# A change to a kernel

A Trainium2 kernel in raw Bass. Each change is traced through the code before it is run; then its result is given, and at the end why.

## The inputs

From the reference program:

~~~python
kernel_name = 'mk_decoder_postln_d2_seqx_r4_b11fa6'
~~~

The reference program's inputs, by name, type and shape:

~~~text
x: float32 [8, 512, 256]
ctx_1024: float32 [8, 512, 256]
mask_BxSxS2_bk1: bool [8, 512, 512]
L0_attn_norm_weight: float32 [256]
L0_attn_router_w: float32 [8, 256]
L0_attn_router_b: float32 [8]
L0_attn_w_hg: float32 [8, 512, 256]
L0_attn_w_out: float32 [8, 256, 256]
L0_xattn_Wq: float32 [256, 256]
L0_xattn_bq: float32 [256]
L0_xattn_Wk: float32 [256, 256]
L0_xattn_bk: float32 [256]
L0_xattn_Wv: float32 [256, 256]
L0_xattn_bv: float32 [256]
L0_xattn_Wo: float32 [256, 256]
L0_xattn_bo: float32 [256]
L0_ffn_Wr: float32 [256, 8]
L0_ffn_norm_w: float32 [8, 256]
L0_ffn_Wg: float32 [8, 256, 512]
L0_ffn_Wu: float32 [8, 256, 512]
L0_ffn_Wd: float32 [8, 512, 256]
L0_ffn_f_norm: float32 [256]
L0_ffn_fWg: float32 [256, 128]
L0_ffn_fWu: float32 [256, 128]
L0_ffn_fWd: float32 [128, 256]
L1_attn_Wq: float32 [256, 64]
L1_attn_Wk: float32 [256, 64]
L1_attn_Wv: float32 [256, 64]
L1_attn_Wo: float32 [64, 256]
L1_attn_bo: float32 [256]
L1_attn_Wg: float32 [256, 1]
L1_attn_bg: float32 [1]
L1_attn_decay_param: float32 [1]
L1_xattn_Wq: float32 [256, 256]
L1_xattn_bq: float32 [256]
L1_xattn_Wk: float32 [256, 256]
L1_xattn_bk: float32 [256]
L1_xattn_Wv: float32 [256, 256]
L1_xattn_bv: float32 [256]
L1_xattn_Wo: float32 [256, 256]
L1_xattn_bo: float32 [256]
L1_ffn_gate_w: float32 [256, 8]
L1_ffn_gate_b: float32 [8]
L1_ffn_expert_w: float32 [8, 256, 256]
L1_ffn_expert_b: float32 [8, 256]
~~~

## The kernel

This version passes the check below. Parts that the changes do not touch are left out, as marked.

~~~python
import math
from contextlib import ExitStack
import concourse.bass as bass
from concourse import mybir
F32 = mybir.dt.float32
BF16 = mybir.dt.bfloat16
U8 = mybir.dt.uint8
U32 = mybir.dt.uint32
ALU = mybir.AluOpType
ACT = mybir.ActivationFunctionType
AX = mybir.AxisListType
P = 128
B = 8
S = 512
D = 256
T = S // P
DH = D // P
# ... lines 18 to 25 left out
    def sb(self, name, shape, dt=F32):
        return self.ctx.enter_context(self.nc.sbuf_tensor(f"{self.stage}_{name}", shape, dt))
# ... lines 28 to 34 left out
def apart(eng, past):
    eng.sem_inc(past, 1)
def wait(eng, sem, count):
    if not isinstance(count, int) or count > 0:
        eng.wait_ge(sem, count)
# ... lines 40 to 54 left out
def stage_front(nc, a, late):
# ... lines 56 to 59 left out
    with ExitStack() as ctx:
# ... lines 61 to 71 left out
        ident = r.sb("ident", [P, P])
        small = r.sb("small", [P, 3 * B * T])
        ssq, msq = (small[:, i * B * T:(i + 1) * B * T].rearrange("p (b t) -> p b t", t=T) for i in range(2))
        st6, mv = r.sb("st6", [P, T, 6]), r.sb("mv", [P, T, 2])
# ... lines 76 to 96 left out
        x_in, v = ([late[:, 5888 + (2 * i + u) * 1024:5888 + (2 * i + u + 1) * 1024].rearrange("p (t d) -> p t d", d=D)
# ... lines 98 to 103 left out
        ps_t, ps_h, ps_g = (r.ps(n, [P, DH, S]) for n in ("ps_t", "ps_h", "ps_g"))
# ... lines 105 to 117 left out
        xn_up, t_up, xnT_up, hg_up, sig_up, g_up, val_up, h_up, o_up, z_up, steps, var_up, rstd_up, x1_up = (r.sem(n) for n in
            ("xn_up", "t_up", "xnT_up", "hg_up", "sig_up", "g_up", "val_up", "h_up", "o_up", "z_up", "steps", "var_up", "rstd_up", "x1_up"))
# ... lines 120 to 127 left out
        def _(sp):
# ... lines 129 to 142 left out
            def rows(b):
                sp.wait_ge(x1_st[b % 2], 16 * (b // 2 + 1))
                wait(sp, pt_up, b - 1)
                sp.dma_start(x_in[b % 2], tok(a["x1"][b])).then_inc(x_in_ld[b % 2], 16)
# ... lines 147 to 184 left out
        def _(pool):
            pool.memset(mhalf, -0.5).then_inc(const_up, 1)
            pool.memset(ident[:, :], 0.0).then_inc(const_up, 1)
            pool.memset(sel, 1.0).then_inc(const_up, 1)
            pool.wait_ge(const_up, 3)
            pool.affine_select(out=ident[:, :], in_=ident[:, :], compare_op=ALU.not_equal, fill=1.0, base=0,
# ... lines 191 to 205 left out
        def _(act):
            def turned(b):
                act.wait_ge(t_up, b + 1)
                wait(act, hg_up, b - 1)
                for k in range(DH):
                    ins = act.activation(xnT[b % 2][:, k, :], ps_t[:, k, :], ACT.Copy, scale=nw[:, k:k + 1])
                ins.then_inc(xnT_up, 1)
            def sigmoids(b):
# ... lines 214 to 217 left out
                act.activation(keep[b % 2], ps_g[:, :, :], ACT.Sigmoid, scale=-1.0).then_inc(sig_up, 1)
            def rows_turned(b):
                act.wait_ge(pt_up, b + 1)
                wait(act, q_up, b - 1)
                act.activation(xT[b % 2], ps_t[:, :, :], ACT.Copy).then_inc(xT_up, 1)
            def high(b, n):
# ... lines 224 to 226 left out
                for h_ in range(DH):
                    kw = dict(scale=SC, bias=bqs[:, h_:h_ + 1]) if n == 0 else dict(bias=bk[:, h_:h_ + 1])
# ... lines 229 to 264 left out
        def _(dve):
            def normalize(b):
                dve.wait_ge(inv_up, b + 1)
                wait(dve, t_up, b - 1)
# ... lines 269 to 296 left out
            def variance(b):
                dve.wait_ge(steps, 2 * b + 1)
                apart(dve, past_dve)
                for t in range(T):
                    ins = dve.bn_aggr(mv[:, t, :], st6[:, t, :])
                ins.then_inc(steps, 1)
                dve.wait_ge(steps, 2 * b + 2)
                dve.tensor_scalar(ve, mv[:, :, 1], 1e-5, None, ALU.add).then_inc(var_up, 1)
            def finish(b):
                dve.wait_ge(rstd_up, b + 1)
                wait(dve, x1_st[b % 2], 16 * (b // 2))
                for t in range(T):
                    ins = dve.tensor_scalar(x1[b % 2][:, t, :], z[:, t, :], mv[:, t, 0:1], rstd[:, t:t + 1], ALU.subtract, ALU.mult)
                ins.then_inc(x1_up, 1)
            def rest(b, n):
                dve.wait_ge(high_up, 2 * b + 2 - n)
                dve.tensor_tensor(full[n][b % 2], full[n][b % 2], parts[n][b % 2][:, 0, :, :], ALU.subtract).then_inc(rest_up, 1)
            def low(b, n):
                dve.wait_ge(mid_up, 2 * b + 2 - n)
                dve.tensor_tensor(parts[n][b % 2][:, 2, :, :], full[n][b % 2], parts[n][b % 2][:, 1, :, :], ALU.subtract).then_inc(low_up, 1)
# ... lines 317 to 322 left out
            dve.tensor_reduce(mask, ident[:, :].rearrange("p (e k) -> p k e", e=E), AX.X, ALU.add).then_inc(soft_v, 1)
# ... lines 324 to 354 left out
            for b in range(B + 1):
# ... lines 356 to 369 left out
                if b >= 1:
                    finish(b - 1)
# ... lines 372 to 379 left out
        def _(pe):
            def turn(b):
                pe.wait_ge(xn_up, b + 1)
                wait(pe, xnT_up, b)
                for k in range(DH):
                    for t in range(T):
                        ins = pe.transpose(ps_t[:, k, t * P:(t + 1) * P], xn[b % 2][:, t, k * P:(k + 1) * P], ident[:, :])
                ins.then_inc(t_up, 1)
# ... lines 388 to 408 left out
            def turn_rows(b):
# ... lines 410 to 413 left out
                for k in range(DH):
                    for t in range(T):
                        ins = pe.transpose(ps_t[:, k, t * P:(t + 1) * P], x_in[b % 2][:, t, k * P:(k + 1) * P], ident[:, :])
# ... lines 417 to 448 left out
            for k in range(DH):
                ins = pe.transpose(ps_mean[:, k, :], mean[:, k * P:(k + 1) * P], ident[0:B, 0:B])
# ... lines 451 to 457 left out
            pe.transpose(ps_small[0:E, 1, 0:B], pr[:, :], ident[0:B, 0:B]).then_inc(soft_t, 1)
# ... lines 459 to 495 left out
class Later:
    def __init__(self, nc, ctx, room):
        sb = self.carve(room)
        self.ident, self.mhalf = sb([P, P]), sb([P, T])
# ... lines 500 to 508 left out
        self.bq, self.bk, self.bv = (sb([P, DH]) for _ in range(3))
        self.bqw, self.bvw = sb([P, DH, P]), sb([P, DH, P])
        self.g_bias, self.cq_w, self.cq_b = sb([P, DH]), sb([P, DH, 2]), sb([P, 1])
        self.v_bias, self.bo = sb([P, D]), sb([P, D])
        self.ew, self.eb = sb([P, DH, E, D]), sb([E, D])
        self.gw, self.gb = sb([P, DH, E]), sb([P, E])
    def carve(self, room):
        at = [0]
        def sb(shape):
            n = math.prod(shape[1:])
            piece = room[0:shape[0], at[0]:at[0] + n]
            at[0] += n
            if len(shape) == 3:
                return piece.rearrange("p (a b) -> p a b", b=shape[2])
            if len(shape) == 4:
                return piece.rearrange("p (a b c) -> p a b c", b=shape[2], c=shape[3])
            return piece
        return sb
    def experts(self, room):
        sb = self.carve(room)
        self.wg, self.wu = ([sb([P, DH, F]) for _ in range(2)] for _ in range(2))
        self.wd, self.nw = [sb([P, F // P, D]) for _ in range(2)], [sb([P, DH]) for _ in range(2)]
    def load_expert(self, sp, a, m, done):
        e, w = m % E, m % 2
        sp.dma_start(self.wg[w][:, :, :], a["L0_ffn_Wg"][e].rearrange("(h p) f -> p h f", p=P)).then_inc(done, 16)
        sp.dma_start(self.wu[w][:, :, :], a["L0_ffn_Wu"][e].rearrange("(h p) f -> p h f", p=P)).then_inc(done, 16)
        sp.dma_start(self.wd[w][:, :, :], a["L0_ffn_Wd"][e].rearrange("(h p) n -> p h n", p=P)).then_inc(done, 16)
        sp.dma_start(self.nw[w][:, :], a["L0_ffn_norm_wP"][e]).then_inc(done, 16)
def stage_attend_route(nc, a, route_w, route_i, route_s, early, late, k):
    HU = H0 // 2
    N = B * H0
    NP = 4
    DROP = S - int(S * 0.9)
    ROUNDS = -(-DROP // 8)
# ... lines 543 to 554 stand in the diff
        vm = r.sb("vm", [P, T, 2, QH, 2 * DK])
        oT = r.sb("oT", [P, 2, S])
        wo = r.sb("wo", [P, 2, D])
        bo = r.sb("bo", [P, D])
# ... lines 559 to 573 stand in the diff
        sel = r.sb("sel", [P, T + 1, E], BF16)
        lg, ex, pos, place, ap_, far, half, one, two = (r.sb(n, [P, T, E]) for n in
            ("lg", "ex", "pos", "place", "ap", "far", "half", "one", "two"))
        pr, rep = r.sb("pr", [P, T, 2 * E]), r.sb("rep", [P, T, 2 * E])
        t8 = r.sb("t8", [P, T, 8])
        mx, sm, rs, top, tot, wab, wcd, ovf, nov = (small[:, 13 + i, :] for i in range(9))
        pf = r.sb("pf", [P, 2, T])
        pi = [r.sb(f"pi{u}", [P, 2, T], U32) for u in range(2)]
        fT = [probs[j // 2][:, 2 * (j % 2):2 * (j % 2) + 2, :] for j in range(4)]
        act_f = [probs[2][:, u, :] for u in range(2)]
        fw = probs[2][:, 2, :].rearrange("p (i h f) -> p i h f", h=DH, f=FF)
        fwd = probs[2][:, 3, 0:D]
        turned = [early[:, (16 + i) * 2 * DH * P:(17 + i) * 2 * DH * P].rearrange("p (h t q) -> p h t q", h=DH, q=P) for i in range(3)]
        fo = [probs[3][:, 2 * u:2 * u + 2, :].rearrange("p j (t d) -> p (j t) d", d=D) for u in range(2)]
        ps_s = [r.ps(f"ps_s{j}", [P, 2, S]) for j in range(2)]
        ps_t = [r.ps(f"ps_t{j}", [P, S]) for j in range(2)]
        ps_v = r.ps("ps_v", [P, S])
        ps_m = r.ps("ps_m", [P, S])
        ps_x = ps_m[:, :].rearrange("p (h t q) -> p h t q", h=DH, q=P)
        ps_x7 = ps_v[:, :].rearrange("p (h t q) -> p h t q", h=DH, q=P)
        ps_l = ps_m[:, 0:2 * E].rearrange("p (t e) -> p t e", e=E)
        ps_p = ps_m[:, 0:(T + 1) * E].rearrange("p (t e) -> p t e", e=E)
        c_ld, const_up, pad_up = r.sem("c_ld"), r.sem("const_up"), r.sem("pad_up")
        past_dve, past_pool, past_pe = (r.sem(n) for n in ("past_dve", "past_pool", "past_pe"))
        qk_ld, v_ld = [r.sem(f"qk_ld{u}") for u in range(2)], r.sem("v_ld")
        x_ld, x2_st = [r.sem(f"x_ld{u}") for u in range(2)], [r.sem(f"x2_st{u}") for u in range(2)]
        s_up, max_up, exp_up, rinv_up, norm_up, t_up = (r.sem(n) for n in
            ("s_up", "max_up", "exp_up", "rinv_up", "norm_up", "t_up"))
        copied = [r.sem(f"copied{t}") for t in range(T)]
        sums_up, left_up, kept_up, vm_up, first_up, vals_up, oT_up, y_up, add_up = (r.sem(n) for n in
            ("sums_up", "left_up", "kept_up", "vm_up", "first_up", "vals_up", "oT_up", "y_up", "add_up"))
        pick, found, xb_up, ln, scale_up, root_up, rms_up, fin_up = (r.sem(n) for n in
            ("pick", "found", "xb_up", "ln", "scale_up", "root_up", "rms_up", "fin_up"))
        xt_up, xsT_up, xT_st, lg_up, lg_v, soft_v, soft_s, link_v, sel_up, pos_up, pos_v, ind_up = (r.sem(n) for n in
            ("xt_up", "xsT_up", "xT_st", "lg_up", "lg_v", "soft_v", "soft_s", "link_v", "sel_up", "pos_up", "pos_v", "ind_up"))
        sent = [r.sem(f"sent{u}") for u in range(2)]
        fn_ld, fn_up, fn_st, f_ld, fT_ld = r.sem("fn_ld"), r.sem("fn_up"), r.sem("fn_st"), r.sem("f_ld"), [r.sem(f"fT_ld{j}") for j in range(4)]
# ... lines 611 to 614 left out
        def place_of(n):
            return n // H0, n // HU % 2, n % HU, n // HU
        def copy_tile(eng, n, t):
            h, m = n % HU, n - 2
            if not 0 <= m < N or ((h, t) in BY_VECTOR) != (eng is nc.vector):
                return
            g, hp = m // HU, m % HU
            if hp % QH == 0:
                wait(eng, first_up if hp < QH else vals_up, g - 1)
            eng.wait_ge(t_up, 4 * m + t + 1)
            dst, src, out = probT[g % 2][:, hp, t, :], ps_t[t % 2][:, :], colsum[g % 2][:, t, hp:hp + 1]
# ... lines 626 to 633 left out
        def _(sp):
# ... lines 635 to 641 left out
            def rows(b):
# ... lines 643 to 645 left out
                sp.dma_start(x_in[b % 2][:, :, :], tok(a["x1"][b])).then_inc(x_ld[b % 2], 16)
            def store_rows(b):
                sp.wait_ge(fin_up, b + 1)
                sp.dma_start(tok(a["x2"][b]), x_in[b % 2][:, :, :]).then_inc(x2_st[b % 2], 16)
            def store_turned(b, i, src):
                sp.wait_ge(xsT_up, 2 * b + i + 1)
                sp.dma_start(a["xT"][b, :, :, 2 * i * P:2 * (i + 1) * P], src[:, :, :, :].rearrange("p h t q -> p h (t q)")).then_inc(xT_st, 16)
            def load_turned(c):
                sp.wait_ge(xT_st, 32 * c + 32)
# ... lines 655 to 660 left out
            for i, n in enumerate(("fWg", "fWu")):
                sp.dma_start(xsT[:, i, :, :], a[f"L0_ffn_{n}"].rearrange("(h p) f -> p h f", p=P)).then_inc(fn_ld, 16)
# ... lines 663 to 667 left out
            for b in range(B):
# ... lines 669 to 674 left out
                if b == 0:
                    sp.wait_ge(fn_up, 2 * DH)
                    sp.dma_start(a["fw"], xsT[:, :, :, :].rearrange("p i h f -> p (i h f)")).then_inc(fn_st, 16)
                if b >= 2:
                    store_turned(b - 2, 0, xsT)
                    store_turned(b - 2, 1, xsT)
# ... lines 681 to 687 left out
            sp.wait_ge(t_up, 4 * N)
            sp.wait_ge(fn_st, 16)
# ... lines 690 to 697 left out
            store_turned(B - 2, 0, xsT)
# ... lines 699 to 737 left out
        @block.gpsimd
        def _(pool):
            pool.memset(sel[:, T, :], 0.0).then_inc(pad_up, 1)
            pool.memset(pr[:, :, :], -1.0).then_inc(pad_up, 1)
            pool.memset(carry[:, :], 0.0).then_inc(pad_up, 1)
            pool.memset(mhalf[:, :], -0.5).then_inc(const_up, 1)
            pool.memset(ident[:, :], 0.0).then_inc(const_up, 1)
            pool.memset(probs[3][:, 0, 0:P], 1.0).then_inc(const_up, 1)
            pool.memset(ones[:, :], 1.0).then_inc(const_up, 1)
            pool.iota(base_i[:, :], pattern=[[S, E]], base=1, channel_multiplier=0).then_inc(const_up, 1)
            pool.wait_ge(const_up, 5)
            pool.affine_select(out=ident[:, :], in_=ident[:, :], compare_op=ALU.not_equal, fill=1.0, base=0,
                               pattern=[[-1, P]], channel_multiplier=1).then_inc(const_up, 1)
            pool.affine_select(out=probs[3][:, 0, 0:P], in_=probs[3][:, 0, 0:P], compare_op=ALU.is_gt, fill=0.0, base=0,
                               pattern=[[1, P]], channel_multiplier=-1).then_inc(const_up, 1)
            pool.tensor_copy(base[:, :], base_i[:, :]).then_inc(const_up, 1)
            pool.wait_ge(const_up, 8)
            pool.tensor_copy(before[:, :], probs[3][:, 0, 0:P]).then_inc(const_up, 1)
            pool.memset(vm[:, :, :, :, :], 0.0).then_inc(pad_up, 1)
            def scatter(b, i):
                n, t = i // T, i % T
                if i == 0:
                    pool.wait_ge(ind_up, b + 1)
                    pool.wait_ge(fin_up, b + 1)
                    apart(pool, past_pool)
                pool.indirect_dma_start(out=a["buf"], out_offset=bass.IndirectOffsetOnAxis(ap=pi[b % 2][:, n, t:t + 1], axis=0),
                                        in_=x_in[b % 2][:, t, :], in_offset=None, bounds_check=E * CAP - 1,
                                        oob_is_err=False).then_inc(sent[b % 2], 16)
            def root(b):
                pool.wait_ge(ln, 3 * b + 3)
                pool.tensor_tensor(scale[:, :], ve[:, :], mhalf[:, :], ALU.pow).then_inc(scale_up, 1)
            def mean_square(b):
                pool.tensor_tensor(rstd[:, :], vr[:, :], mhalf[:, :], ALU.pow).then_inc(root_up, 1)
                pool.wait_ge(scale_up, b + 1)
# ... lines 772 to 783 stand in the diff
                    pool.wait_ge(c_ld, 48)
                pool.wait_ge(x_ld[b % 2], 16 * (b // 2 + 1))
                x = x_in[b % 2]
                pool.tensor_tensor(x[:, :, :], x[:, :, :], row(bo[:, :]).to_broadcast([P, T, D]), ALU.add).then_inc(xb_up, 1)
            for n in range(LAST):
                b, u, h, g = place_of(n)
                if b >= 2 and (u, h) == (0, 1):
                    root(b - 2)
                if n < N:
                    normalize(n)
                if n == 5:
                    pool.wait_ge(fn_ld, 48)
                    for i in range(2):
# ... lines 797 to 802 stand in the diff
                c, i = (n - 2) // H0 - 3, (n - 2) % H0
                if c >= 0 and i < 2 * T:
                    scatter(c, i)
            for i in range(2 * T):
                scatter(B - 3, i)
            add_bias(B - 1)
            pool.wait_ge(vals_up, 2 * B)
            for w in (k.m_wq[:, :, :], k.m_wk[:, :, :], k.m_wv[:, :, :], k.m_wo[:, :]):
                pool.memset(w, 0.0).then_inc(k_pad, 1)
            pool.memset(k.gv[:, :, :], 0.0)
# ... lines 813 to 818 stand in the diff
            pool.memset(k.masked[:, :], MASKED)
            pool.memset(k.mhalf[:, :], -0.5)
            pool.tensor_copy(k.ident[:, :], ident[:, :])
            pool.iota(k.age_i[:, :], pattern=[[1, 1]], base=0, channel_multiplier=-1).then_inc(k_pad, 1)
            pool.wait_ge(k_pad, 5)
            pool.tensor_copy(k.age[:, :], k.age_i[:, :])
            for i in range(2 * T):
                scatter(B - 1, i)
            pool.wait_ge(k_ld, 16 * 35)
            pool.tensor_copy(k.bqw[:, :, :], col(k.bq[:, :]).to_broadcast([P, DH, P]))
            pool.tensor_copy(k.bvw[:, :, :], col(k.bv[:, :]).to_broadcast([P, DH, P]))
        @block.scalar
        def _(act):
            def exponentials(n, j):
                if n >= N:
                    return
                if j == 0:
                    wait(act, t_up, 4 * (n - NP + 1))
                act.wait_ge(max_up, 2 * n + j + 1)
                if n == NP - 1 and j == 0:
                    act.wait_ge(const_up, 9)
                for t in (2 * j, 2 * j + 1):
                    ins = act.activation(probs[n % NP][:, t, :], ps_s[j][:, t % 2, :], ACT.Exp,
                                         bias=nmax[n % 2][:, t:t + 1], accum_out=rsum[n % 2][:, t:t + 1])
                ins.then_inc(exp_up, 1)
            def turned_rows(b, i, dst, src):
                act.wait_ge(xt_up, 2 * b + i + 1)
# ... lines 846 to 851 stand in the diff
            def softmax(b):
                act.wait_ge(soft_v, b + 1)
                act.activation(ex[:, :, :], lg[:, :, :], ACT.Exp).then_inc(soft_s, 1)
# ... lines 855 to 860 stand in the diff
                wait(act, f_up, c - 1)
                act.activation(act_f[c % 2], ps_s[c % 2][:, 0, :], ACT.Gelu).then_inc(gelu_up, 1)
            def fallback(c):
                act.wait_ge(f_up, c + 1)
                wait(act, fo_st[c % 2], 16 * (c // 2))
                for j in range(2):
                    ins = act.activation(fo[c % 2][:, 2 * j:2 * j + 2, :], ps_t[j][:, :].rearrange("p (t d) -> p t d", d=D), ACT.Copy)
                ins.then_inc(fo_up, 1)
            act.wait_ge(const_up, 1)
            act.activation(warm[:, :], mhalf[:, 0:1], ACT.Exp)
            for n in range(LAST):
                b, u, h, g = place_of(n)
                copy_tile(act, n, 0)
                if h == 6 and g >= 2:
                    turned_output(g - 2)
                exponentials(n, 0)
                copy_tile(act, n, 1)
                copy_tile(act, n, 2)
                exponentials(n, 1)
                copy_tile(act, n, 3)
                if b >= 2:
                    if (u, h) in ((0, 4), (0, 6)):
                        turned_rows(b - 2, h // 2 - 2, xsT, ps_x)
                    if (u, h) == (1, 0):
                        softmax(b - 2)
            turned_rows(B - 2, 0, xsT, ps_x)
            turned_output(2 * B - 2)
            gated(0)
            turned_rows(B - 2, 1, turned[0], ps_x)
            gated(1)
            fallback(0)
            softmax(B - 2)
            turned_output(2 * B - 1)
# ... lines 894 to 904 left out
        def _(dve):
# ... lines 906 to 911 left out
            def reciprocal(n):
# ... lines 913 to 916 left out
                dve.reciprocal(rinv[n % 2][:, :], rsum[n % 2][:, :]).then_inc(rinv_up, 1)
# ... lines 918 to 922 left out
            def search(g, h, places):
# ... lines 924 to 926 left out
                for step in (3 * (h - 3) + place_ for place_ in places):
                    n = (step - 1) // 2
                    if step == 0:
                        dve.wait_ge(sums_up, g + 1)
                        wait(dve, pick, start)
                        dve.tensor_scalar(left[:, ::-1], ps_m[0:HU, :], -1.0, None, ALU.mult).then_inc(left_up, 1)
                    elif step == 2 * ROUNDS + 1:
                        dve.wait_ge(found, g + 1)
                        dve.tensor_scalar(kept[:, ::-1], left[:, :], GONE, None, ALU.not_equal).then_inc(pick, 1)
                    elif step % 2:
# ... lines 937 to 940 left out
                        apart(dve, past_dve)
                        dve.max(m8[:, :], left[:, :]).then_inc(pick, 1)
# ... lines 943 to 945 left out
                    else:
                        last = n == ROUNDS - 1
                        dve.wait_ge(pick, start + 2 * n + 1 + last)
                        apart(dve, past_dve)
                        dve.match_replace(left[:, :], m8[:, :], left[:, :], GONE).then_inc(found if last else pick, 1)
            def mask_values(g):
                dve.wait_ge(kept_up, g + 1)
                dve.wait_ge(pad_up, 4)
                dve.wait_ge(v_ld, 16 * (g + 1))
                for q4 in range(2):
                    ins = dve.tensor_tensor(vm[:, :, q4, :, q4 * DK:(q4 + 1) * DK],
                                            v[:, :, q4 * QH * DK:(q4 + 1) * QH * DK].rearrange("p t (j d) -> p t j d", d=DK),
                                            ps_m[:, 0:T * HU].rearrange("p (t q j o) -> p t q j o", t=T, q=2, o=1)[:, :, q4, :, :]
                                            .to_broadcast([P, T, QH, DK]), ALU.mult)
                ins.then_inc(vm_up, 1)
            def add(b, i, src):
                x = x_in[b % 2]
                dve.wait_ge(y_up, 2 * b + i + 1)
                dve.wait_ge(xb_up, b + 1)
                dve.tensor_tensor(x[:, 2 * i:2 * i + 2, :], src[:, :].rearrange("p (t d) -> p t d", t=2),
                                  x[:, 2 * i:2 * i + 2, :], ALU.add).then_inc(add_up, 1)
            def stats(b):
                dve.wait_ge(add_up, 2 * b + 2)
                for t in range(T):
                    ins = dve.bn_stats(st6[:, t, :], x_in[b % 2][:, t, :])
                ins.then_inc(ln, 1)
                dve.wait_ge(ln, 3 * b + 1)
                wait(dve, fin_up, b)
                apart(dve, past_dve)
                for t in range(T):
                    ins = dve.bn_aggr(mv[:, t, :], st6[:, t, :])
                ins.then_inc(ln, 1)
                dve.wait_ge(ln, 3 * b + 2)
# ... lines 979 to 990 stand in the diff
                dve.tensor_tensor(lg[:, 2 * i:2 * i + 2, :], ps_l[:, :, :], col(rms[b % 2][:, 2 * i:2 * i + 2]).to_broadcast([P, 2, E]),
                                  ALU.mult).then_inc(lg_v, 1)
            def logits_last(b):
                dve.wait_ge(lg_up, 2 * b + 2)
                dve.wait_ge(rms_up, b + 1)
                dve.tensor_tensor(lg[:, :, :], ps_p[:, 0:T, :], col(rms[b % 2][:, :]).to_broadcast([P, T, E]), ALU.mult).then_inc(lg_v, 2)
            def shifted(b):
                dve.wait_ge(lg_v, 2 * b + 2)
                link(dve.tensor_reduce(mx[:, :], lg[:, :, :], AX.X, ALU.max))
                join()
                dve.tensor_tensor(lg[:, :, :], lg[:, :, :], col(mx[:, :]).to_broadcast([P, T, E]), ALU.subtract).then_inc(soft_v, 1)
            def shares(b):
                dve.wait_ge(soft_s, b + 1)
                link(dve.tensor_reduce(sm[:, :], ex[:, :, :], AX.X, ALU.add))
                join()
                link(dve.reciprocal(rs[:, :], sm[:, :]))
                join()
                link(dve.tensor_tensor(pr[:, :, 0:E], ex[:, :, :], col(rs[:, :]).to_broadcast([P, T, E]), ALU.mult))
            def best(b):
                join()
                apart(dve, past_dve)
                for t in range(T):
                    ins = dve.max(t8[:, t, :], pr[:, t, :])
                link(ins)
                join()
                link(dve.memset(t8[:, :, 2:8], -1.0))
            def chosen(b):
                join()
                apart(dve, past_dve)
                for t in range(T):
                    ins = dve.match_replace(rep[:, t, :], t8[:, t, :], pr[:, t, :], -1.0)
                link(ins)
                join()
# ... lines 1024 to 1048 left out
            def slots(b):
                join()
                dve.tensor_scalar(pf[:, 0, :], top[:, :], -1.0, None, ALU.add)
                link(dve.scalar_tensor_tensor(pf[:, 1, :], tot[:, :], -1.0, top[:, :], ALU.add, ALU.subtract))
# ... lines 1053 to 1061 left out
                link(dve.tensor_tensor(two[:, :, :], place[:, :, :], col(top[:, :]).to_broadcast([P, T, E]), ALU.not_equal))
                join()
                dve.tensor_tensor(one[:, :, :], one[:, :, :], ap_[:, :, :], ALU.mult)
                link(dve.tensor_tensor(two[:, :, :], two[:, :, :], ap_[:, :, :], ALU.mult))
                join()
                dve.tensor_reduce(wab[:, :], one[:, :, :], AX.X, ALU.add)
                link(dve.tensor_reduce(wcd[:, :], two[:, :, :], AX.X, ALU.add))
                join()
                dve.tensor_tensor(route_w[:, b, 0, :], wab[:, :], nov[:, :], ALU.mult)
                link(dve.tensor_tensor(route_w[:, b, 1, :], wcd[:, :], nov[:, :], ALU.mult))
                join()
                link(dve.scalar_tensor_tensor(wab[:, :], route_w[:, b, 0, :], 2.0, route_w[:, b, 1, :], ALU.add, ALU.add))
                join()
                dve.tensor_tensor(route_s[:, b, :], wab[:, :], rms[b % 2][:, :], ALU.mult)
            def hidden(c):
                dve.wait_ge(gelu_up, c + 1)
                dve.tensor_tensor(act_f[c % 2], act_f[c % 2], ps_s[c % 2][:, 1, :], ALU.mult).then_inc(hid_up, 1)
            for n in range(LAST):
                b, u, h, g = place_of(n)
                maxima(n, 0)
                reciprocal(n - 1)
                copy_tile(dve, n, 0)
                if h == 0 and g >= 2:
                    mask_values(g - 2)
                search(g - 1, h, (0,))
                maxima(n, 1)
                copy_tile(dve, n, 1)
                copy_tile(dve, n, 2)
                search(g - 1, h, (1, 2, 3) if h == HU - 1 else (1, 2))
                copy_tile(dve, n, 3)
                if b >= 1 and u == 1 and h in (6, 7):
                    add(b - 1, h - 6, ps_m)
                if b >= 2 and (u, h) == (0, 0):
                    stats(b - 2)
# ... lines 1096 to 1103 stand in the diff
                    shifted(b - 2)
                if b >= 3 and (u, h) == (1, 0):
                    weights(b - 3)
                if b >= 2 and (u, h) == (1, 1):
                    shares(b - 2)
                if b >= 2 and (u, h) == (1, 2):
                    best(b - 2)
# ... lines 1111 to 1117 stand in the diff
            logits(B - 2, 0)
            search(2 * B - 1, 5, (0, 1, 2))
            hidden(0)
            search(2 * B - 1, 6, (0, 1, 2))
            search(2 * B - 1, 7, (0, 1, 2, 3))
            logits(B - 2, 1)
            shifted(B - 2)
            mask_values(2 * B - 1)
            hidden(1)
            shares(B - 2)
            best(B - 2)
            chosen(B - 2)
            positions(B - 2)
            places(B - 2)
            slots(B - 2)
            add(B - 1, 0, ps_m)
# ... lines 1134 to 1140 stand in the diff
            shares(B - 1)
            best(B - 1)
            chosen(B - 1)
            positions(B - 1)
            places(B - 1)
            slots(B - 1)
            hidden(3)
            weights(B - 1)
            for c in range(4, B):
                hidden(c)
        @block.tensor
        def _(pe):
            def values(g, four, t):
                if not 0 <= g < 2 * B:
                    return
                if (four, t) == (0, 0):
                    pe.wait_ge(vm_up, g + 1)
                    wait(pe, oT_up, g)
                for j in range(QH):
                    ins = pe.matmul(ps_v[32 * j:32 * j + 32, :], vm[:, t, four, j, :], probT[g % 2][:, QH * four + j, t, :],
                                    start=(four == 0 and t == 0), stop=(four == 1 and t == T - 1))
                if t == T - 1:
                    ins.then_inc((first_up, vals_up)[four], 1)
            def scores(n, j):
                if n >= N:
                    return
                c = n // CH
                q_, keys = chunk_of(c)
                if j == 0 and n % CH == 0:
                    wait(pe, qk_ld[c % 2], 192 * ((c + 1) // 2))
                wait(pe, exp_up, 2 * (n - 1) + j + 1)
                for t in (2 * j, 2 * j + 1):
                    ins = pe.matmul(ps_s[j][:, t % 2, :], q_[:, n % CH, t * P:(t + 1) * P], keys[:, n % CH, :],
                                    start=True, stop=True)
                ins.then_inc(s_up, 1)
            def turn(m, t):
                if not 0 <= m < N:
                    return
                if m == 0 and t == 0:
                    pe.wait_ge(const_up, 6)
                if t == 0:
# ... lines 1182 to 1188 stand in the diff
                pe.wait_ge(pick, PICK * (g + 1))
                if g % 2 == 0:
                    wait(pe, add_up, 2 * (b - 1))
                elif b >= 2:
                    pe.wait_ge(lg_v, 2 * (b - 2) + 2)
                else:
# ... lines 1195 to 1201 stand in the diff
                    pe.wait_ge(copied[t], HU * (g + 1))
                wait(pe, vm_up, g)
                for t in range(T):
                    ins = pe.transpose(ps_m[0:HU, t * P:(t + 1) * P], colsum[g % 2][:, t, :], ident[:, :])
                ins.then_inc(sums_up, 1)
            def output(b, i, dst):
                if (b, i) == (0, 0):
                    pe.wait_ge(c_ld, 48)
                pe.wait_ge(oT_up, 2 * b + 2)
                if dst is ps_m and i == 0:
                    pe.wait_ge(left_up, min(2 * b + 3, 2 * B))
                    if b >= 1:
                        pe.wait_ge(pos_v, b)
                elif dst is ps_m:
                    pe.wait_ge(add_up, 2 * b + 1)
                for t in (2 * i, 2 * i + 1):
                    for g in range(2):
                        ins = pe.matmul(dst[:, (t % 2) * D:(t % 2 + 1) * D], oT[:, g, t * P:(t + 1) * P], wo[:, g, :],
                                        start=(g == 0), stop=(g == 1))
                ins.then_inc(y_up, 1)
            def turn_rows(b, i, dst):
                pe.wait_ge(fin_up, b + 1)
                if dst is ps_x and i == 0:
                    pe.wait_ge(left_up, min(2 * b + 4, 2 * B))
                elif dst is ps_x:
                    pe.wait_ge(lg_v, 2 * b + 1)
                for t in range(2):
                    for h in range(DH):
                        ins = pe.transpose(dst[:, h, t, :], x_in[b % 2][:, 2 * i + t, h * P:(h + 1) * P], ident[:, :])
                ins.then_inc(xt_up, 1)
            def logits(b, i, src, dst):
                pe.wait_ge(xsT_up, 2 * b + (i + 1 if dst is ps_l else 2))
                for t in range(2):
                    for h in range(DH):
                        ins = pe.matmul(dst[:, t, :], src[:, h, t, :], wr[:, h, :], start=(h == 0), stop=(h == DH - 1))
                ins.then_inc(lg_up, 1)
# ... lines 1238 to 1257 left out
            def down(c):
# ... lines 1259 to 1263 left out
                for t in range(T):
                    ins = pe.matmul(ps_t[t // 2][:, t % 2 * D:(t % 2 + 1) * D], act_f[c % 2][:, t * P:(t + 1) * P], fwd, start=True, stop=True)
                ins.then_inc(f_up, 1)
            scores(0, 0)
            for n in range(LAST):
# ... lines 1269 to 1284 left out
                if b >= 1 and u == 1 and h in (6, 7):
                    output(b - 1, h - 6, ps_m)
                if b >= 2 and u == 0 and h in (4, 6):
                    turn_rows(b - 2, h // 2 - 2, ps_x)
                if b >= 2 and u == 0 and h in (5, 7):
                    logits(b - 2, h // 2 - 2, xsT, ps_l)
# ... lines 1291 to 1302 left out
            logits(B - 2, 0, xsT, ps_l)
# ... lines 1304 to 1313 left out
            output(B - 1, 0, ps_m)
# ... lines 1315 to 1327 left out
def stage_experts(nc, a, route_w, route_i, route_s, k):
# ... lines 1329 to 1331 left out
    with ExitStack() as ctx:
        r = Room(nc, ctx, "ex")
        xs = [r.sb(f"xs{j}", [P, T, D]) for j in range(3)]
        xsT, out = ([r.sb(f"{n}{u}", s) for u in range(2)] for n, s in (("xsT", [P, DH, S]), ("out", [P, T, D])))
# ... lines 1336 to 1339 left out
        st6, mv, ve, rstd = r.sb("st6", [P, T, 6]), r.sb("mv", [P, T, 2]), r.sb("ve", [P, T]), r.sb("rstd", [P, T])
        sg, decay = r.sb("sg", [P, 1]), r.sb("decay", [P, FADE + 1])
        ps_t = r.ps("ps_t", [P, DH, S])
# ... lines 1343 to 1347 left out
        t_up, xsT_up, gu_up, gelu_up, hid_up, d_up, out_up = (r.sem(n) for n in
            ("t_up", "xsT_up", "gu_up", "gelu_up", "hid_up", "d_up", "out_up"))
        prod_up, kept_up, x2_ld, gat, m_f, m_var, m_root, m_x3, past_dve, past_pool = (r.sem(n) for n in
            ("prod_up", "kept_up", "x2_ld", "gat", "m_f", "m_var", "m_root", "m_x3", "past_dve", "past_pool"))
# ... lines 1352 to 1371 left out
        def _(pool):
# ... lines 1373 to 1381 left out
            apart(pool, past_pool)
# ... lines 1383 to 1389 left out
        def _(act):
            def turn(m):
                u = m % 2
                wait(act, w_ld[u], 64 * (m // 2))
                act.wait_ge(t_up, m + 1)
                wait(act, gu_up, FT * (m - 1))
                for h in range(DH):
                    ins = act.activation(xsT[u][:, h, :], ps_t[:, h, :], ACT.Copy, scale=nw[u][:, h:h + 1])
# ... lines 1398 to 1417 left out
        def _(dve):
            def combine(part):
# ... lines 1420 to 1438 left out
                elif part == 5:
                    dve.wait_ge(m_f, 5)
                    apart(dve, past_dve)
                    for t in range(T):
                        ins = dve.bn_aggr(mv[:, t, :], st6[:, t, :])
                    ins.then_inc(m_f, 1)
                    dve.wait_ge(m_f, 6)
                    dve.tensor_scalar(ve[:, :], mv[:, :, 1], 1e-5, None, ALU.add).then_inc(m_var, 1)
                else:
                    dve.wait_ge(m_root, 1)
                    for t in range(T):
                        ins = dve.tensor_scalar(k.x3[0][:, t, :], z[:, t, :], mv[:, t, 0:1], rstd[:, t:t + 1], ALU.subtract, ALU.mult)
# ... lines 1451 to 1474 left out
        def _(pe):
            def turn(m):
                pe.wait_ge(ld[m % 3], 16 * (m // 3 + 1))
                wait(pe, xsT_up, m)
                for h in range(DH):
                    for t in range(T):
                        ins = pe.transpose(ps_t[:, h, t * P:(t + 1) * P], xs[m % 3][:, t, h * P:(h + 1) * P], k.ident[:, :])
                ins.then_inc(t_up, 1)
# ... lines 1483 to 1497 left out
            for m in range(NU):
# ... lines 1499 to 1501 left out
                for j in range(FT):
                    wait(pe, hid_up, FT * m + j - 1)
                    for wt, ps in ((wg[u], ps_g[j % 2]), (wu[u], ps_u[j % 2])):
                        for h in range(DH):
                            ins = pe.matmul(ps[:, :], wt[:, h, j * P:(j + 1) * P], xsT[u][:, h, :], start=(h == 0), stop=(h == DH - 1))
# ... lines 1507 to 1517 left out
def moments(dve, then, z, st6, mv, ve, past_dve):
    for t in range(T):
        ins = dve.bn_stats(st6[:, t, :], z[:, t, :])
    then(ins)
    apart(dve, past_dve)
    for t in range(T):
        ins = dve.bn_aggr(mv[:, t, :], st6[:, t, :])
    then(ins)
    return dve.tensor_scalar(ve[:, :], mv[:, :, 1], 1e-5, None, ALU.add)
def normalized(dve, out, z, mv, rstd):
    for t in range(T):
        ins = dve.tensor_scalar(out[:, t, :], z[:, t, :], mv[:, t, 0:1], rstd[:, t:t + 1], ALU.subtract, ALU.mult)
    return ins
def stage_tail(nc, a, route_w, route_i, route_s, k):
# ... lines 1532 to 1534 left out
    with ExitStack() as ctx:
        r = Room(nc, ctx, "ta")
        ident, mhalf, stay, x3 = k.ident, k.mhalf, route_s, k.x3
# ... lines 1538 to 1540 left out
        x_in, fb = ([r.sb(f"{n}{u}", [P, T, D]) for u in range(2)] for n in ("x", "fb"))
# ... lines 1542 to 1544 left out
        qT, kT, oT = (r.sb(n, [P, S]) for n in ("qT", "kT", "oT"))
# ... lines 1546 to 1556 left out
        nmax, rsum, rinv = ([r.sb(f"{n}{j}", [P, 1]) for j in range(2)] for n in ("nmax", "rsum", "rinv"))
# ... lines 1558 to 1578 left out
        past_dve, past_pool, past_sp = (r.sem(n) for n in ("past_dve", "past_pool", "past_sp"))
# ... lines 1580 to 1594 left out
        def _(sp):
            def load(b):
                u = b % 2
                sp.dma_start(x_in[u][:, :, :], tok(a["x2"][b])).then_inc(ld[u], 16)
# ... lines 1599 to 1607 left out
            for s_ in range(B + 3):
# ... lines 1609 to 1614 left out
                if has(s_ - 1) and has(s_ + 1):
                    sp.wait_ge(x_s, T * s_)
                    sp.wait_ge(x_v, 2 * s_)
                    apart(sp, past_sp)
# ... lines 1619 to 1623 left out
        def _(pool):
            def gather(b):
                apart(pool, past_pool)
# ... lines 1627 to 1663 left out
        def _(act):
# ... lines 1665 to 1677 left out
            def m_read(b):
                act.wait_ge(m_o, b + 1)
                wait(act, m_y, b)
                act.activation(oT[:, :], ps_o[:, :], ACT.Copy).then_inc(m_oT, 1)
# ... lines 1682 to 1767 left out
        def _(dve):
            def m_front(b, part):
                u = b % 2
                if part == 0:
                    dve.wait_ge(ld[u], 32 * ((b - 1) // 2) + 32)
                    wait(dve, m_x3, b - 1)
                    for t in range(T):
                        ins = dve.tensor_scalar(z[:, t, :], x_in[u][:, t, :], stay[:, b, t:t + 1], None, ALU.mult)
# ... lines 1776 to 1789 left out
                elif part == 5:
                    dve.wait_ge(m_f, 5 * (b - 1) + 4)
                    apart(dve, past_dve)
# ... lines 1793 to 1831 left out
            def x_maxima(b, t):
# ... lines 1833 to 1836 left out
                apart(dve, past_dve)
# ... lines 1838 to 1841 left out
            def x_out(b, t):
# ... lines 1843 to 1845 left out
                dve.reciprocal(rinv[j][:, :], rsum[j][:, :]).then_inc(x_rinv, 1)
# ... lines 1847 to 1851 left out
                dve.scalar_tensor_tensor(zx[:, t, :], ps_o[:, 0:D], rinv[j][:, 0:1], x4b[:, t, :], ALU.mult, ALU.add).then_inc(x_z, 1)
# ... lines 1853 to 1865 left out
            def g_soft(c, first):
# ... lines 1867 to 1873 left out
                if first:
# ... lines 1875 to 1878 left out
                    then(dve.tensor_tensor(lg[:, :, :], lg[:, :, :], bc(mx[:, :]), ALU.subtract))
# ... lines 1880 to 2001 left out
        def _(pe):
            def turn(src):
                for h in range(DH):
                    for t in range(T):
                        ins = pe.transpose(ps_w[:, h, t * P:(t + 1) * P], src[:, t, h * P:(h + 1) * P], ident[:, :])
# ... lines 2007 to 2041 left out
            def m_out(b):
# ... lines 2043 to 2045 left out
                for t in range(T):
                    ins = pe.matmul(ps_y[:, t, :], oT[:, t * P:(t + 1) * P], m_wo[:, :], start=True, stop=True)
# ... lines 2048 to 2087 left out
            def x_exT(b, t):
# ... lines 2089 to 2092 left out
                for k in range(T):
                    ins = pe.transpose(ps_v[:, k, :], ex[j][:, k * P:(k + 1) * P], ident[:, :])
# ... lines 2095 to 2116 left out
            def g_turn_gates(c):
                pe.wait_ge(g_gate, 2 * c + 2)
                wait(pe, m_z2, min(c + 3, B))
                for t in range(T):
                    ins = pe.transpose(ps_gT[:, t, :], gate[c % 2][:, t, :], ident[:, :])
# ... lines 2122 to 2212 left out
def decoder(nc, a):
# ... lines 2214 to 2222 left out
    with ExitStack() as ctx:
        route_w = ctx.enter_context(nc.sbuf_tensor("route_w", [P, B, 3, T], F32))
        route_s = ctx.enter_context(nc.sbuf_tensor("route_s", [P, B, T], F32))
        route_i = ctx.enter_context(nc.sbuf_tensor("route_i", [P, B, 2, T], U32))
        late = ctx.enter_context(nc.sbuf_tensor("late", [P, H0 // 2 * T * S], F32))
# ... lines 2228 to 2268 left out
~~~

## The check

Each version is built for the chip and then run in the instruction-level simulator with its race detector on. The run must end, and the outputs must be finite and agree with the reference within bounds. A version can fail by a data race, a semaphore race, a deadlock, NaN or inf, wrong values, a read of memory that it has not written, or a refusal by the build. The simulator fills memory that was never written with NaN and refuses most reads of bytes that still belong to an earlier tile.

## Change 1, to the kernel above

~~~diff
--- before.py
+++ after.py
@@ -543,12 +543,13 @@
     PICK = 2 * ROUNDS + 1
     GONE = -3.0e38
     BIG = 16384.0
-    BY_VECTOR = ((0, 1), (1, 1), (2, 0), (3, 0), (5, 1))
+    BY_VECTOR = ((0, 1), (1, 1), (2, 0), (3, 0), (5, 1), (6, 1))
     LAST = N + 2
     with ExitStack() as ctx:
         r = Room(nc, ctx, "xa")
         probT = [room[:, :].rearrange("p (j t s) -> p j t s", t=T, s=S) for room in (early, late)]
         probs = [r.sb(f"probs{u}", [P, T, S]) for u in range(NP)]
+        diag = [r.sb(f"diag{u}", [P, T, P]) for u in range(2)]
         q = [r.sb(f"q{u}", [NK, CH, S], BF16) for u in range(2)]
         k_ = [r.sb(f"k{u}", [NK, CH, S], BF16) for u in range(2)]
         v = r.sb("v", [P, T, HU * DK])
@@ -559,15 +560,15 @@
         x_in = [r.sb(f"x_in{u}", [P, T, D]) for u in range(2)]
         ident = r.sb("ident", [P, P])
         colsum = [r.sb(f"colsum{u}", [P, T, HU]) for u in range(2)]
-        left = r.sb("left", [HU, S])
+        marks = r.sb("marks", [P, S])
+        left, kept = marks[0:HU, :], marks[32:32 + HU, :]
         warm = r.sb("warm", [P, 1])
         m8 = r.sb("m8", [HU, 8])
-        kept = r.sb("kept", [HU, S])
         small = r.sb("small", [P, 22, T])
         nmax, rsum, rinv, rms = ([small[:, 2 * i + u, :] for u in range(2)] for i in range(4))
         st6, mv = r.sb("st6", [P, T, 6]), r.sb("mv", [P, T, 2])
         ve, vr, scale, rstd, mhalf = (small[:, 8 + i, :] for i in range(5))
-        xsT = r.sb("xsT", [P, DH, 2, P])
+        xsT = oT[:, 1, :].rearrange("p (h t q) -> p h t q", h=DH, q=P)
         wr = r.sb("wr", [P, DH, E])
         before, ones = r.sb("before", [P, P], BF16), r.sb("ones", [P, P], BF16)
         base_i, base, carry = r.sb("base_i", [P, E], mybir.dt.int32), r.sb("base", [P, E]), r.sb("carry", [P, E])
@@ -772,12 +773,17 @@
                 pool.tensor_tensor(rms[b % 2][:, :], ve[:, :], scale[:, :], ALU.mult).then_inc(root_up, 1)
                 pool.wait_ge(root_up, 2 * b + 2)
                 pool.tensor_tensor(rms[b % 2][:, :], rms[b % 2][:, :], rstd[:, :], ALU.mult).then_inc(rms_up, 1)
+            def finish(b):
+                pool.wait_ge(scale_up, b + 1)
+                for t in range(T):
+                    ins = pool.tensor_scalar(x_in[b % 2][:, t, :], x_in[b % 2][:, t, :], mv[:, t, 0:1], scale[:, t:t + 1],
+                                            ALU.subtract, ALU.mult)
+                ins.then_inc(fin_up, 1)
             def normalize(n):
                 pool.wait_ge(rinv_up, n + 1)
-                apart(pool, past_pool)
-                for t in range(T):
-                    ins = pool.tensor_scalar(probs[n % NP][:, t, :], probs[n % NP][:, t, :], rinv[n % 2][:, t:t + 1], 1.0,
-                                             ALU.mult, ALU.mult)
+                wait(pool, t_up, 4 * (n - 1))
+                for t in range(T):
+                    ins = pool.tensor_scalar(diag[n % 2][:, t, :], ident[:, :], rinv[n % 2][:, t:t + 1], 1.0, ALU.mult, ALU.mult)
                 ins.then_inc(norm_up, 1)
             def add_bias(b):
                 if b == 0:
@@ -797,6 +803,7 @@
                         for h_ in range(DH):
                             pool.tensor_scalar(xsT[:, i, h_, :], xsT[:, i, h_, :], pf[:, 0, h_:h_ + 1], 1.0, ALU.mult, ALU.mult).then_inc(fn_up, 1)
                 if b >= 2 and (u, h) == (0, 1):
+                    finish(b - 2)
                     mean_square(b - 2)
                 if b >= 1 and (u, h) == (1, 5):
                     add_bias(b - 1)
@@ -813,6 +820,7 @@
             for i in range(2):
                 scatter(B - 2, i)
             root(B - 1)
+            finish(B - 1)
             mean_square(B - 1)
             for i in range(2, 2 * T):
                 scatter(B - 2, i)
@@ -846,6 +854,7 @@
                 if dst is xsT:
                     wait(act, xT_st, 32 * b + 16 * i)
                     act.wait_ge(fn_st, 16)
+                    act.wait_ge(y_up, 2 * b + 2)
                 else:
                     act.wait_ge(vals_up, 2 * B - 1)
                 act.activation(dst[:, :, :, :], src[:, :, :, :], ACT.Copy).then_inc(xsT_up, 1)
@@ -855,6 +864,11 @@
             def turned_output(g):
                 act.wait_ge(vals_up, g + 1)
                 wait(act, y_up, 2 * (g // 2))
+                if g % 2:
+                    act.wait_ge(fn_st, 16)
+                    held = g - 1
+                    wait(act, xT_st, 16 * held)
+                    wait(act, lg_up, held)
                 act.activation(oT[:, g % 2, :], ps_v[:, :], ACT.Copy).then_inc(oT_up, 1)
             def gated(c):
                 act.wait_ge(gu_up, c + 1)
@@ -979,12 +993,6 @@
                 wait(dve, rms_up, b)
                 dve.tensor_scalar(ve[:, :], mv[:, :, 1], 1.0 + 1e-6, 1e-11, ALU.mult, ALU.add)
                 dve.tensor_scalar(vr[:, :], mv[:, :, 1], 1e-5, None, ALU.add).then_inc(ln, 1)
-            def finish(b):
-                dve.wait_ge(scale_up, b + 1)
-                for t in range(T):
-                    ins = dve.tensor_scalar(x_in[b % 2][:, t, :], x_in[b % 2][:, t, :], mv[:, t, 0:1], scale[:, t:t + 1],
-                                            ALU.subtract, ALU.mult)
-                ins.then_inc(fin_up, 1)
             def logits(b, i):
                 dve.wait_ge(lg_up, 2 * b + i + 1)
                 dve.wait_ge(rms_up, b + 1)
@@ -1096,8 +1104,6 @@
                 if b >= 3 and (u, h) == (0, 1):
                     places(b - 3)
                     slots(b - 3)
-                if b >= 2 and (u, h) == (0, 2):
-                    finish(b - 2)
                 if b >= 2 and u == 0 and h in (5, 7):
                     logits(b - 2, h // 2 - 2)
                 if b >= 2 and (u, h) == (0, 7):
@@ -1111,7 +1117,6 @@
                     chosen(b - 2)
                 if b >= 2 and (u, h) == (1, 5):
                     positions(b - 2)
-            finish(B - 2)
             search(2 * B - 1, 3, (0, 1, 2))
             weights(B - 3)
             search(2 * B - 1, 4, (0, 1, 2))
@@ -1134,7 +1139,6 @@
             add(B - 1, 1, ps_v)
             stats(B - 1)
             weights(B - 2)
-            finish(B - 1)
             hidden(2)
             logits_last(B - 1)
             shifted(B - 1)
@@ -1182,7 +1186,8 @@
                     pe.wait_ge(norm_up, m + 1)
                 wait(pe, copied[(t + 2) % T], m + (t >= 2))
                 for i in range(T):
-                    ins = pe.transpose(ps_t[t % 2][:, i * P:(i + 1) * P], probs[m % NP][:, i, t * P:(t + 1) * P], ident[:, :])
+                    ins = pe.matmul(ps_t[t % 2][:, i * P:(i + 1) * P], probs[m % NP][:, i, t * P:(t + 1) * P], diag[m % 2][:, i, :],
+                                    start=True, stop=True)
                 ins.then_inc(t_up, 1)
             def masks(g):
                 b = (g + 2) // 2
@@ -1195,7 +1200,7 @@
                     pe.wait_ge(left_up, g + 1)
                 apart(pe, past_pe)
                 for t in range(T):
-                    ins = pe.transpose(ps_m[:, t * HU:(t + 1) * HU], kept[:, t * P:(t + 1) * P], ident[0:HU, 0:HU])
+                    ins = pe.transpose(ps_m[:, t * HU:(t + 1) * HU], kept[:, t * P:(t + 1) * P], ident[32:32 + HU, 32:32 + HU])
                 ins.then_inc(kept_up, 1)
             def sums(g):
                 for t in range(T):
~~~

### Trace

1. Hunks in order.
 - `BY_VECTOR` gains `(6, 1)`; new `diag`, two [P, T, P] fp32.
 - `left` and `kept` become rows 0 and 32 onward of one `marks`; `xsT` becomes a view of `oT[:, 1, :]`.
 - Pool gets `finish(b)` (`x_in`, `mv`, `scale`, `fin_up`); `normalize` writes `diag`, waits on `t_up`, loses `apart`.
 - Pool calls `finish(b - 2)` and `finish(B - 1)`.
 - `turned_rows` waits on `y_up`; `turned_output`, for odd g, on `fn_st`, `xT_st`, `lg_up`.
 - DVE loses `finish` and its three calls.
 - PE `turn` becomes a matmul with `diag`; `masks` reads `ident[32:32 + HU, ...]`.

2. Sizes. h reaches 7 as `HU - 1`, so HU = 8, H0 = 16, N = 128, LAST = 130. `diag` adds 2·4·128·4 = 4096 bytes per partition. `left` and `kept` took 2048 each and `marks` takes 2048; the old `xsT` took 2·2·128·4 = 2048. Net growth is 0, so space is not at issue.

3. Does `turn` still give normalized transposed probabilities? The Trainium skill's TensorE page gives `lhsT.T @ rhs`. lhsT is `probs[m % NP][:, i, t * P:(t + 1) * P]` (query by key) and rhs is diagonal, so out[key, q] = probs[q, key]·rinv[q], with zeros added. Each of the four i has its own 128 columns and `start=True, stop=True`; a later start clears bits but not data, and no group continues. Values agree.

4. `diag` lifetimes. `normalize(n)` waits `4 * (n - 1)` on `t_up`: for n = 2 that is 4, all of turn(0); for n = 127 it is 504, turns 0..125. Slot n % 2 was last read by turn(n - 2). The new read of raw `probs` follows `norm_up`, then `rinv_up`, then the exponentials. Their overwrite waits `4 * (n - NP + 1)`, so turn(n - 4) has finished reading. `ident` is complete by `pool.wait_ge(const_up, 8)`: five increments precede, and all three of the next group must arrive. No unwritten bytes are read.

5. Can the new `t_up` wait close a cycle? turn(n - 2) needs `norm_up` n - 1, from an earlier Pool iteration, plus copies by ACT and DVE. DVE issues `reciprocal(n)` at iteration n + 1, after its iteration-n copies, so Pool already trailed those. The copies are gated by `t_up` and probT release, not by `normalize(n)`. No cycle appears.

6. `finish` on Pool. `root(b)` waits `ln` at 3b + 3, after statistics and additions, on the same queue. `finish` waits `scale_up` b + 1, so Pool's own `scale` has landed. `mv` is rewritten by `bn_aggr` only after `wait(dve, fin_up, b)`. Stores, PE row turns and scatters still wait on `fin_up`. The instruction's two pointer scalars are both fp32 and in SBUF.

7. Is some batch never finished? Pool's call stands at b >= 2, (0, 1). n = 33 gives batch 0; n = 129, the last trip, gives b = 8 and batch 6 = B - 2. The tail calls batch 7. DVE `stats(B - 2)` runs at n = 128, so its inputs arrive. `stats(B - 1)` needs `fin_up` 7, already issued by Pool at n = 129. `scatter(B - 2, ...)` needs 7 as well. Eight increments serve all.

8. `marks`. DVE reads `left` at partition 0 and writes `kept` at partition 32; there is one tensor input, so the cross-quadrant two-input hazard does not arise. `kept` and the identity slice both start at 32, so the PE operands share row group 1, and that diagonal block is an identity. Could this be a row-tile PSUM collision? The other printed `ps_m` writers use 128 contraction rows, and `masks` uses one row group throughout; no second small row tile writes that bank in this stage.

9. `xsT` over `oT[:, 1, :]`. 512 floats split into h = 2, t = 2, q = 128: the old shape. The object passed is the same one, so `dst is xsT` holds. Is the initial fW content lost? The first odd write, g = 1, waits `fn_st` 16, the completed store.

10. Does `turned_rows(b, ...)` destroy an attention output still needed? In loop batch 2 it handles batch 0 and waits `y_up` 2, both outputs of batch 0. In general 2b + 2 covers the last reader, and the next odd output is written at (1, 6), after rows at (0, 4) and (0, 6) on the same ACT queue.

11. Does an odd `turned_output` destroy row data? At loop batch b it is g = 2b - 1, held = 2b - 2. `xT_st` 16(2b - 2) = 32(b - 1) covers both stores of batches 0..b - 2. `lg_up` 2b - 2 covers both logits of the same batches. For g = 3: 32 and 2, exactly batch 0. For g = 15: 224 and 14, through batch 6. The WAR is closed.

12. Can these waits deadlock? Logits(b - 2, 1) is issued at (0, 7), well before (1, 6). In the tail, g = 15 follows `vals_up` 16, which needs `mask_values(15)`, which DVE issues after `logits(B - 2, 1)`, so 14 logits are implied. The SP stores of b - 2 sit in its loop b, and need `xsT_up` from (0, 6). SP lines 669 to 674 before them, and 699 to 737 holding the last `turned[0]` store, are left out. An SP wait there on something later than (1, 6) would hang; no printed line shows one.

13. The `(6, 1)` copy. At h = 6, hp = 4, so DVE now waits `vals_up` g - 1. ACT's tile 0 at the same step waits for the same count, and values(g - 2) depends on `mask_values(g - 2)`, issued by DVE at h = 0. No cycle. Each (h, t) still has one owner, so `copied[1]` counts stay. DVE and ACT increments on it alternate, but turn(m, 3) waits `copied[1]` at m + 1 before turn(m + 1, 1) feeds the next copy: ordered.

14. The dropped `apart`. It is `eng.sem_inc(past, 1)`. No printed line waits on the stage's `past_pool`, so no printed count depends on it; the Trainium skill does not state a need for it here.

15. Every traced hazard has a wait. The riskiest access is the odd output written over row data in `oT[:, 1, :]`, closed by `wait(act, xT_st, 16 * held)` and `wait(act, lg_up, held)`. The remaining exposure is a hang through unseen SP order. A pass is forecast.

Verdict before the run: it passes the check (chance of passing: 77 in 100).

### Result

The version passed the check. It also gave the right result on a Trainium2 chip.

## Why change 1 passed

A near version failed with a semaphore race:

~~~text
SemaphoreRace: Activation (I-5445) waits for semaphore $142 xa_xT_st >= 208, which can be met by SP (I-2268) (incremented it to 208) and also by SP (I-2270) (incremented it to 224): on hardware the wait may pass after either.
~~~

From that version to this one:

~~~diff
--- before.py
+++ after.py
@@ -867,5 +867,5 @@
                 if g % 2:
                     act.wait_ge(fn_st, 16)
-                    held = g - 1 - (g == 2 * B - 1)
+                    held = g - 1
                     wait(act, xT_st, 16 * held)
                     wait(act, lg_up, held)
~~~

The riskiest spot is ACT's `turned_output(15)`. It overwrites `oT[:, 1, :]`, which is also `xsT`, while SP may still be storing batch 6 from it. `held = g - 1` gives 14, so ACT waits for `xT_st` at 224: fourteen stores of 16, two for each of batches 0 to 6. Batch 7's rows are not turned in the printed ACT lines up to this call; its stores likely come later. At 224, then, every store issued so far must have landed.

The near version subtracted 1 when `g == 2 * B - 1` and waited for 208, thirteen stores. Only the first batch-6 store reads `xsT`; the second likely reads `turned[0]`, as ACT's `turned_rows(B - 2, 1, turned[0], ps_x)` suggests. The message says 208 "can be met by SP (I-2268)" and also by I-2270, likely these two. I-2270's increments can fill the count while the `xsT` store is unfinished.

The Trainium skill's DMA page gives the rule: completion is not FIFO per issuing engine, and two DMAs in flight sharing one semaphore can satisfy a wait for the earlier one. In the loop the wait also equals the whole total: at g = 13 it is 192, twelve stores. `wait(act, lg_up, held)` covers the PE reads. The near version on a chip: not run.

The trace in hindsight. Step 11 decided it: "For g = 15: 224 and 14, through batch 6" names the right line and count. It treated the total only as covering the stores, and did not ask whether another store in flight could meet it, which is the near version's fault.

Step 13 is false in "DVE and ACT increments on it alternate". For t = 1, DVE copies h = 0, 1, 5, 6 and ACT copies 2, 3, 4, 7. The order it needed still comes from PE's wait on `copied[1]` at m + 1.

Step 12 rested on left-out SP lines, including the place of the last `turned[0]` store; the passing run settles its doubt about a hang. Step 14 leaned on the absence of a printed wait on `past_pool`; the result shows no failure there.

To carry over. When a buffer is merged with one that DMAs still store from, check, for each wait on a semaphore shared by several stores, that every store the wait does not count is ordered after the wait or after the stores it counts; otherwise let the wait count that store too, not just those up to the store that reads the buffer, or give that store its own semaphore.
